# A change to a kernel

A Trainium2 kernel in raw Bass. Each change is traced through the code before it is run; then its result is given, and at the end why.

## The inputs

From the reference program:

~~~python
kernel_name = 'mk_flamingo_gated_d1_seqx_r4_c4e83a'
~~~

The reference program's inputs, by name, type and shape:

~~~text
x: float32 [8, 512, 256]
ctx_1024: float32 [8, 512, 256]
g_xattn: float32 [1]
g_ffn: float32 [1]
L0_xattn_Wq: float32 [256, 256]
L0_xattn_Wk: float32 [256, 256]
L0_xattn_Wv: float32 [256, 256]
L0_xattn_Wo: float32 [256, 256]
L0_ffn_Wg: float32 [256, 8]
L0_ffn_bg: float32 [8]
L0_ffn_W1: float32 [8, 256, 256]
L0_ffn_b1: float32 [8, 256]
L0_ffn_W2: float32 [8, 256, 256]
L0_ffn_b2: float32 [8, 256]
~~~

## The kernel

This version passes the check below. Parts that the changes do not touch are left out, as marked.

~~~python
from contextlib import ExitStack
import concourse.bass as bass
from concourse import mybir
ALU = mybir.AluOpType
ACT = mybir.ActivationFunctionType
AX = mybir.AxisListType
F32 = mybir.dt.float32
BF16 = mybir.dt.bfloat16
I32 = mybir.dt.int32
U32 = mybir.dt.uint32
P = 128
D = 256
KC = D // P
H = 16
EPS = 1e-5
T8 = 8
E = 8
DE = D + E
RING = 8
OUT = 4
EARLY = 2 * RING
SPREAD = 16 * T8
WARM = 7
LATE = 16 * (E // 2) * 3
W1 = KC * D + KC
W1_RING = 4
MEAN, RSTD, TOK = D + E, D + E + 1, D + E + 2
ROW = D + E + 4
C_ID, C_TRI, C_REV, C_BASE, C_TRI8 = 0, P, 2 * P, 2 * P + 8, 2 * P + 16
C_TOK = C_TRI8 + 64
C_NUM = C_TOK + 32
C_BLK = C_NUM + E * 32
C_END = C_BLK + 2
def wait(eng, sem, value):
    if isinstance(value, int) and value <= 0:
        return
    eng.wait_ge(sem, value)
# ... lines 38 to 43 left out
    def __init__(self, eng, sem, call, per_call):
        self.eng, self.sem, self.base, self.per, self.at = eng, sem, call * per_call, per_call, 0
# ... lines 46 to 53 left out
def flamingo_block(nc, x, x_t, ctx_t, g_x, g_f, w_kv, w_qg, w_o, wo_t, bg, w1b, w2, b2, consts, out):
    tokens = x.shape[0]
    tiles = tokens // P
    pairs = tiles // 2
    region = P + tokens
    blocks = tiles + E - 1
    last_pair = pairs - 1
    last_batch = pairs // 2 - 1
# ... lines 62 to 64 left out
    rows = nc.dram_tensor("routed_rows", (E * region, ROW), F32).ap()
    with ExitStack() as stack:
        def sb(name, shape, dt=F32):
            return stack.enter_context(nc.sbuf_tensor("sb_" + name, shape, dt))
        def ps(name, shape):
            return stack.enter_context(nc.psum_tensor("ps_" + name, shape, F32))
        def sem(name):
            return stack.enter_context(nc.semaphore(name))
# ... lines 73 to 76 left out
        wog = sb("wog", [P, KC, DE])
# ... lines 78 to 109 left out
        ot = sb("ot", [P, KC, 2, P])
# ... lines 111 to 156 left out
        to = ps("to", [P, 512])
        pr = ps("pr", [P, 1024])
        qo = ps("qo", [P, 1024])
# ... lines 160 to 163 left out
        def rows_of(j):
            return xs[j // 2][:, 2 * (j % 2):2 * (j % 2) + 2, :]
        def row_numbers(m):
            first = 4 if isinstance(m, int) and m == last_batch else 0
            return pos_i[:, first:first + 4]
        def rank_ps(m, first, end):
            bank = qo[:, 448:512] if isinstance(m, int) and m == last_batch else av
            return bank[:, first:end]
# ... lines 172 to 193 left out
        cn_done, ot_done, ot_out, wo_done = sem("cn_done"), sem("ot_done"), sem("ot_out"), sem("wo_done")
        res_step, res_var, res_pow = sem("res_step"), sem("res_var"), sem("res_pow")
        pick_step, oh_done, rank_done = sem("pick_step"), sem("oh_done"), sem("rank_done")
        pos_step, rank_read, pos_done = sem("pos_step"), sem("rank_read"), sem("pos_done")
        routed = sem("routed")
# ... lines 199 to 210 left out
        def slots(eng, pre, slot, end=None, first=2, last=2, step=2):
            pre()
            for k in range(first):
                slot(k, k % step, k // 2)
            with eng.Fori(0, (pairs - first - last) // step) as turn:
                for k in range(first, first + step):
                    slot(step * turn + k, k % step, step // 2 * turn + k // 2)
            for k in range(pairs - last, pairs - 2 if end else pairs):
                slot(k, k % step, k // 2)
            if end:
                end()
        def has(k, shift):
            return not isinstance(k, int) or 0 <= k + shift < pairs
        def block_slots(eng, slot, skew, first=EARLY):
            with eng.Fori(first // RING, blocks // RING) as turn:
                for q in range(RING):
                    slot(RING * turn + q, q, turn)
            for b in range(blocks - blocks % RING, blocks + skew):
                slot(b, b % RING, b // RING)
        def divide(eng, n):
            eng.wait_ge(om_done, n + 1)
            eng.wait_ge(rt_done, n + 1)
            wait(eng, ot_done, n)
            eng.tensor_tensor(cn[:].rearrange("p u h i -> p h u i"), om[:].rearrange("p h (u i) -> p h u i", u=2),
                              rt[:].rearrange("p (u i) -> p u i", u=2).unsqueeze(1).broadcast_to([P, H, 2, H]),
                              ALU.mult).then_inc(cn_done, 1)
        def landed(sems, q, t, ahead, count):
            return sems[(q + ahead) % 2], count * (t + (q + ahead) // 2 + 1)
# ... lines 239 to 241 left out
        def load_ct(eng, n, i):
            wait(eng, kv_done, n - 1 if not isinstance(n, int) or n > 1 else 0)
            eng.dma_start(ct[i][:].rearrange("p a b c -> p (a b c)"),
                          ctx_t[bass.ds(n, 1)].rearrange("a p f -> p (a f)")).then_inc(ct_in[i], 16)
        def load_xt(eng, n, i):
            wait(eng, q_done, n - 1 if not isinstance(n, int) or n > 1 else 0)
            eng.dma_start(xt[i][:].rearrange("p a b c -> p (a b c)"),
                          x_t[bass.ds(n, 1)].rearrange("a p f -> p (a f)")).then_inc(xt_in[i], 16)
# ... lines 250 to 253 left out
        def spread_v(eng, n, i, blocks_of):
            wait(eng, av_done, n - 1 if not isinstance(n, int) or n > 1 else 0)
            eng.wait_ge(yv_out, n + 1)
            for t in blocks_of:
# ... lines 258 to 260 left out
        def _(sp):
            def late_w2(e):
                sp.dma_start(w2_sb[:, bass.ds(e, 2)], w2[:, bass.ds(e, 2)]).then_inc(late_in, 16)
            def late_w1(e):
                sp.dma_start(w1_all[:, bass.ds(e, 2), :], w1b.rearrange("e p f -> p e f")[:, bass.ds(e, 2)]).then_inc(late_in, 16)
# ... lines 266 to 300 left out
            def fetch(b, q, turn):
                row = sp.value_load(tab[0:1, 0, bass.ds(b, 1)], min_val=0, max_val=(E - 1) * region + tokens)
                wait(sp, yf_done, b - RING + 1)
                sp.dma_start(xb[q], rows[bass.ds(row, P), :]).then_inc(xb_in[q], 16)
            sp.wait_ge(tab_done, 1)
            sp.wait_ge(routed, 32 * (last_pair - 3))
            for b in range(EARLY):
                fetch(b, b % RING, b // RING)
            sp.wait_ge(tab_done, 2)
            sp.wait_ge(routed, 32 * pairs)
            sp.wait_ge(pad_in, 16 * E // 2)
            block_slots(sp, fetch, 0)
# ... lines 313 to 315 left out
        def _(pe):
            def project_kv(n, i, s):
                for kc in range(KC):
                    last = pe.matmul(pr[:, s * 512:(s + 1) * 512], lhsT=ct[i][:, kc, s, :], rhs=wkv[:, :, kc, :],
                                     start=(kc == 0), stop=(kc == KC - 1))
                if s == 1:
                    last.then_inc(kv_done, 1)
            def project_first(v, s):
# ... lines 324 to 326 left out
                if s == 1:
                    last.then_inc((k0_done, kv_done)[v], 1)
            def project_264(src, w, dst, done, halves=(0, 1)):
                for s in halves:
                    for kc in range(KC):
                        last = pe.matmul(dst[:, s * 512:s * 512 + DE], lhsT=src[:, kc, s, :], rhs=w[:, kc, :],
                                         start=(kc == 0), stop=(kc == KC - 1))
                if 1 in halves:
                    last.then_inc(done, 1)
            def project_q(n, i):
                wait(pe, qn_done, n)
                wait(pe, res_step, 3 * (n - 3) + 1 if not isinstance(n, int) or n > 2 else 0)
                project_264(xt[i], wqg_c, qo, q_done)
            def project_q_last():
                pe.wait_ge(xt_in[1], 16 * (pairs // 2))
                pe.wait_ge(yk_out, pairs)
                pe.wait_ge(yv_out, pairs)
                project_264(xt[1], wqg_c, pr, q_done)
            def scores(n, i):
                pe.wait_ge(yq_out, n + 1)
# ... lines 347 to 355 left out
            def transpose_a(n):
                pe.wait_ge(exp_done, n + 1)
                wait(pe, at_out, n)
                for r in range(4):
                    last = pe.transpose(tr[:, r * P:(r + 1) * P], pe_x[:, r * P:(r + 1) * P], ident)
                last.then_inc(at_done, 1)
            def values(n, i, batch):
                pe.wait_ge(at_out, n + 1)
                wait(pe, om_done, n)
                if batch is not None:
                    pe.wait_ge(rank_read, 2 * batch + 2)
                for r in range(4):
# ... lines 368 to 374 left out
            def transpose_o(n):
                pe.wait_ge(cn_done, n + 1)
                wait(pe, ot_out, n)
                if isinstance(n, int) and n == 0:
                    pe.wait_ge(wog_ok, 1)
                for kc in range(KC):
                    for u in range(2):
                        q = (kc * 2 + u) * P
                        last = pe.transpose(to[:, q:q + P],
                                            cn[:, u, 8 * kc:8 * kc + 8, :].rearrange("p h i -> p (h i)"), ident)
                last.then_inc(ot_done, 1)
            def project_o(n):
                pe.wait_ge(ot_out, n + 1)
                pe.wait_ge(qn_done, n + 3)
                if isinstance(n, int) and n == 0:
                    pe.wait_ge(wog_ok, 1)
                project_264(ot, wog, qo, wo_done)
            def project_o_13(s):
                if s == 0:
                    pe.wait_ge(ot_out, last_pair - 1)
                    pe.wait_ge(res_step, 3 * (last_pair - 3) + 1)
                project_264(ot, wog, qo, wo_done, (s,))
            def project_o_14(s):
                if s == 0:
                    pe.wait_ge(ot_out, last_pair)
                    pe.wait_ge(qn_done, pairs)
                project_264(ot_14, wog, pr, wo_done, (s,))
            def project_o_15():
                pe.wait_ge(ot_out, pairs)
                pe.wait_ge(res_step, 3 * (last_pair - 2) + 1)
                project_264(ot, wog, qo, wo_done)
            def ranks(m):
                pe.wait_ge(oh_done, m + 1)
                if not isinstance(m, int) or m < last_batch:
                    pe.wait_ge(om_done, 2 * m + 3 if not isinstance(m, int) or m < last_batch - 1 else pairs)
                pe.matmul(rank_ps(m, 0, 5 * E), lhsT=tri[:], rhs=oh_b[:].rearrange("p s e -> p (s e)"), start=True, stop=False)
                for s in range(4):
                    last = pe.matmul(rank_ps(m, (s + 1) * E, 5 * E), lhsT=ones[:],
                                     rhs=oh_b[:, s].unsqueeze(1).broadcast_to([P, 4 - s, E]), start=False, stop=(s == 3))
                last.then_inc(rank_done, 1)
            def slot(k, q, t):
                pe.wait_ge(*landed(kb_in, q, t, 0, SPREAD))
                scores(k, q)
                if has(k, 2):
                    pe.wait_ge(*landed(ct_in, q, t, 2, 16))
                    pe.wait_ge(yk_out, k + 2)
                    pe.wait_ge(yv_out, k + 2)
                    project_kv(k + 2, q, 0)
                if has(k, -1):
                    transpose_o(k - 1)
                transpose_a(k)
                if has(k, 1):
                    pe.wait_ge(*landed(xt_in, q, t, 1, 16))
                    project_q(k + 1, 1 - q)
                batch = t - 1 if q == 1 and has(k, -3) else None
                if batch is not None:
                    ranks(batch)
                if has(k, 2):
                    project_kv(k + 2, q, 1)
                if has(k, -1):
                    project_o(k - 1)
                if isinstance(k, int) and k == 0:
                    wo_gates()
                pe.wait_ge(*landed(vb_in, q, t, 0, SPREAD))
                values(k, q, batch)
            def wo_gates():
                pe.wait_ge(wo_in, 32)
                for hc in range(KC):
                    for kc in range(KC):
                        last = pe.matmul(to[:, hc * E:(hc + 1) * E], lhsT=wo_sb[:, kc, hc * P:(hc + 1) * P],
# ... lines 445 to 450 left out
            def pre():
                warm()
                pe.wait_ge(ct_in[0], 16)
                pe.wait_ge(wkv_in[0], 16)
                for s in range(2):
                    project_first(0, s)
                pe.wait_ge(wq_in, 16)
                for kc in range(KC):
                    last = pe.matmul(qo[:, 0:DE], lhsT=mean_w[:], rhs=wqg[:, kc, :], start=(kc == 0), stop=(kc == KC - 1))
                last.then_inc(mean_done, 1)
                pe.wait_ge(wkv_in[1], 16)
                project_first(1, 0)
                pe.wait_ge(wqg_ok, 1)
                pe.wait_ge(xt_in[0], 16)
                project_q(0, 0)
                project_first(1, 1)
                pe.wait_ge(ct_in[1], 16)
                pe.wait_ge(yk_out, 1)
                project_kv(1, 1, 0)
                pe.wait_ge(yv_out, 1)
                project_kv(1, 1, 1)
                pe.wait_ge(cst_in, 16)
                pe.wait_ge(zero_ok, 1)
            def end():
                n = last_pair - 1
                pe.wait_ge(kb_in[0], SPREAD * (pairs // 2))
                scores(n, 0)
                project_q_last()
                transpose_o(n - 1)
                transpose_a(n)
                project_o_13(0)
                pe.wait_ge(vb_in[0], SPREAD * (pairs // 2))
                values(n, 0, None)
                pe.wait_ge(kb_in[1], SPREAD * (pairs // 2))
                scores(n + 1, 1)
                transpose_o(n)
                project_o_13(1)
                project_o_14(0)
                transpose_a(n + 1)
                project_o_14(1)
                pe.wait_ge(vb_in[1], SPREAD * (pairs // 2))
                values(n + 1, 1, None)
                pe.wait_ge(late_in, LATE)
                pe.wait_ge(tab_done, 1)
                transpose_b(0, 0)
                transpose_b(1, 1)
                layer1(0, 0, 0)
                transpose_o(n + 1)
                layer1(1, 1, 0)
                transpose_b(2, 0)
                ranks(last_batch - 1)
                project_o_15()
                layer2(0, 0)
                transpose_b(3, 1)
            def transpose_b(b, i):
                pe.wait_ge(xbn_done, b + 1)
                wait(pe, xbt_out, b - 1)
                if isinstance(b, int) and b == 0:
                    pe.wait_ge(res_step, 3 * (last_pair - 1) + 1)
                for kc in range(KC):
                    last = pe.transpose(x_t_ps[i][:, kc * P:(kc + 1) * P], xbn[i][:, kc * P:(kc + 1) * P], ident)
                last.then_inc(xbt_done, 1)
            def layer1(b, q, turn):
                i = q % 2
                pe.wait_ge(xbt_out, b + 1)
                pe.wait_ge(w1_done, b + 1)
                wait(pe, gelu_done, b - 1)
                for ic in range(KC):
                    for kc in range(KC):
                        last = pe.matmul(h_ps[i][:, ic * P:(ic + 1) * P],
                                         lhsT=w1_sb[q % W1_RING][:, kc * D + ic * P:kc * D + (ic + 1) * P],
                                         rhs=xbt[i][:, kc, :], start=(kc == 0), stop=(kc == KC - 1))
                last.then_inc(h_done, 1)
            def layer2(b, i):
                ex = pe.value_load(tab[0:1, 1, bass.ds(b, 1)], min_val=0, max_val=E - 1)
                pe.wait_ge(gelu_done, b + 1)
                wait(pe, yb_done, b - 1)
                if isinstance(b, int) and b == 0:
                    pe.wait_ge(rank_read, 2 * last_batch)
                if isinstance(b, int) and b == 1:
                    pe.wait_ge(ot_out, pairs)
                for ic in range(KC):
                    last = pe.matmul(y_ps[i], lhsT=ht[i][:, ic, :],
                                     rhs=w2_sb[:, bass.ds(ex, 1), ic, :].rearrange("p a d -> p (a d)"),
                                     start=(ic == 0), stop=(ic == KC - 1))
                last.then_inc(y_done, 1)
            def expert_slot(b, q, turn):
                i = q % 2
                known = isinstance(b, int)
                if not known or b < blocks:
                    layer1(b, q, turn)
                if not known or b > 0:
                    layer2(b - 1, 1 - i)
                if not known or b + 2 < blocks:
                    transpose_b(b + 2, i)
            slots(pe, pre, slot, end)
            for b in range(2, EARLY):
                if b == 5:
                    layer1(5, 5, 0)
                    pe.wait_ge(res_step, 3 * last_pair + 1)
                    ranks(last_batch)
                    layer2(4, 0)
                    transpose_b(7, 1)
                else:
                    expert_slot(b, b % RING, b // RING)
                if b == RING + 2:
                    pe.wait_ge(lap_done, 1)
                    pe.matmul(lap_ps, lhsT=ones[:], rhs=lap_d[:], start=True, stop=True).then_inc(lap_spread, 1)
            block_slots(pe, expert_slot, 1)
        @block.scalar
        def _(act):
            def scale_q(n, src=qo):
                act.wait_ge(q_done, n + 1)
                act.wait_ge(ln_pow, n + 1)
                wait(act, yq_out, n)
                act.copy(x_sb[:, bass.ds(2 * n, 2), D:DE], src[:].rearrange("p (s c) -> p s c", s=2)[:, :, D:DE])
                for s in range(2):
                    last = act.activation(q_n[:, s, :], src[:, 512 * s:512 * s + D], ACT.Copy, scale=rstd[:, s:s + 1])
                last.then_inc(qn_done, 1)
            def exps(n):
                act.wait_ge(sub_done, n + 1)
                act.activation(pe_x[:], pe_x[:], ACT.Exp, scale=float(H) ** -0.5).then_inc(exp_done, 1)
            def copy_at(n):
                act.wait_ge(at_done, n + 1)
                wait(act, av_done, n)
                act.copy(at[:, :, 0:3:2, :], tr[:].rearrange("p (a u i) -> p a u i", a=16, u=2)).then_inc(at_out, 1)
            def copy_ot(n, dst=ot):
                act.wait_ge(ot_done, n + 1)
                if dst is ot:
                    wait(act, wo_done, n if not isinstance(n, int) or n < last_pair else n - 1)
                act.copy(dst[:].rearrange("p k s (c t) -> p k (s c) t", c=4),
                         to[:].rearrange("p (k t b) -> p k b t", k=KC, b=T8)).then_inc(ot_out, 1)
            def slot(k, q, t):
                if has(k, 3):
                    load_ct(act, k + 3, 1 - q)
                if has(k, 2):
                    load_x(act, k + 2, q, 16 * (t + 1))
                    load_xt(act, k + 2, q)
                exps(k)
                if has(k, -1):
                    copy_ot(k - 1)
                copy_at(k)
                if has(k, 1):
                    scale_q(k + 1)
            def pre():
                for v in range(2):
                    act.dma_start(wkv[:, v], w_kv[v]).then_inc(wkv_in[v], 16)
                load_x(act, 0, 0, 0)
                act.wait_ge(const_step, 1)
                act.activation(gelu_0[:], mean_w[:, 0:2], ACT.Exp)
                load_x(act, 1, 1, 0)
                act.dma_start(wo_sb, w_o).then_inc(wo_in, 16)
                act.dma_start(wog[:, :, 0:D], wo_t).then_inc(wo_in, 16)
                act.dma_start(gates[:, 0:1], g_x.partition_broadcast(P)).then_inc(gate_in, 16)
                act.dma_start(gates[:, 1:2], g_f.partition_broadcast(P)).then_inc(gate_in, 16)
                act.dma_start(bg_sb[:], bg.partition_broadcast(P)).then_inc(gate_in, 16)
                act.wait_ge(zero_ok, 1)
                act.wait_ge(kb_clear[0], 1)
                spread_k(act, 0, 0, range(4))
                scale_q(0)
                load_ct(act, 2, 0)
                act.wait_ge(vb_clear[0], 1)
                spread_v(act, 0, 0, range(1, T8, 2))
                act.wait_ge(gate_in, 48)
                act.activation(tg[:], gates[:], ACT.Tanh).then_inc(tanh_ok, 1)
            def expert_slot(b, q, turn):
                i = q % 2
                known = isinstance(b, int)
                if not known or b < blocks:
                    gelu(b, q)
                if not known or b + 2 < blocks:
                    copy_xbt(b + 2, i)
                if not known and q == RING - W1_RING + 1:
                    act.wait_ge(tab_done, 2)
                if not known or b + 3 < blocks:
                    copy_w1(b + 3, q + 3)
            def copy_w1(b, q):
# ... lines 628 to 642 left out
            def end():
                n = last_pair - 1
                exps(n)
                copy_ot(n - 1)
                copy_at(n)
                scale_q(n + 1, pr)
                spread_v(act, n + 1, 1, range(1, T8, 2))
                copy_ot(n, ot_14)
                exps(n + 1)
                copy_at(n + 1)
                act.activation(gelu_0[:], tg[:], ACT.Gelu)
                act.wait_ge(tab_done, 1)
# ... lines 655 to 664 left out
            copy_w1(3, 3)
            for b in range(1, RING):
                expert_slot(b, b, 0)
            block_slots(act, expert_slot, 0, RING)
        @block.vector
        def _(dve):
# ... lines 671 to 682 left out
            def turn_k(n, i):
                dve.wait_ge(kv_done, n + 1)
                dve.transpose(y_k[i][:].rearrange("p (t j) -> p j t", j=H),
                              pr[:].rearrange("p (s v h j) -> p v j s h", s=2, v=2, h=H)[:, 0]).then_inc(yk_out, 1)
            def turn_v(n, i):
                dve.transpose(y_v[i][:].rearrange("p (t h) -> p h t", h=H),
                              pr[:].rearrange("p (s v h j) -> p v h s j", s=2, v=2, h=H)[:, 1]).then_inc(yv_out, 1)
            def turn_first(v):
                dve.wait_ge((k0_done, kv_done)[v], 1)
                part = pr[:, 512 * v:512 * v + 512]
                if v == 0:
                    dve.transpose(y_k[0][:].rearrange("p (t j) -> p j t", j=H),
                                  part.rearrange("p (s h j) -> p j s h", s=2, h=H)).then_inc(yk_out, 1)
                else:
                    dve.transpose(y_v[0][:].rearrange("p (t h) -> p h t", h=H),
                                  part.rearrange("p (s h j) -> p h s j", s=2, h=H)).then_inc(yv_out, 1)
# ... lines 699 to 703 left out
            def scores_of():
                return so[:].rearrange("p (t j) -> p t j", j=H)
            def largest(n):
                dve.wait_ge(score_done, n + 1)
                dve.tensor_reduce(mx[:], scores_of(), AX.X, ALU.max).then_inc(max_done, 1)
            def shift(n):
                wait(dve, at_done, n)
                dve.wait_ge(max_done, n + 1)
                dve.tensor_tensor(pe_x[:].rearrange("p (t j) -> p t j", j=H), scores_of(),
                                  mx[:].unsqueeze(2).broadcast_to([P, 32, H]), ALU.subtract).then_inc(sub_done, 1)
            def sums(n):
                dve.wait_ge(exp_done, n + 1)
                dve.tensor_reduce(sm[:], pe_x[:].rearrange("p (t j) -> p t j", j=H), AX.X, ALU.add).then_inc(sum_done, 1)
            def invert(n):
                dve.wait_ge(sum_done, n + 1)
                wait(dve, rt_done, n)
                dve.reciprocal(rs[:].rearrange("p (r s c) -> p r c s", r=4, s=2),
                               sm[:].rearrange("p (r c s) -> p r c s", r=4, s=2)).then_inc(inv_done, 1)
            def turn_inverse(n):
                dve.wait_ge(inv_done, n + 1)
                wait(dve, cn_done, n)
                dve.transpose(rt[:], rs[:]).then_inc(rt_done, 1)
            def turn_o(n):
                wait(dve, cn_done, n)
                dve.wait_ge(av_done, n + 1)
                dve.transpose(om[:], av[:].rearrange("p (t h) -> p h t", h=H)).then_inc(om_done, 1)
            def residual(n, j, src=qo):
                wait(dve, routed, 32 * (n - 3) if not isinstance(n, int) or n > 3 else 0)
                if isinstance(n, int) and n == 0:
                    dve.wait_ge(tanh_ok, 1)
                dve.wait_ge(wo_done, n + 1)
                dve.scalar_tensor_tensor(rows_of(j)[:, :, 0:DE], src[:].rearrange("p (s c) -> p s c", s=2)[:, :, 0:DE],
                                         tg[:, 0:1], x_sb[:, bass.ds(2 * n, 2), :], ALU.mult, ALU.add).then_inc(res_step, 1)
            def stats_1(n, j):
                dve.wait_ge(res_step, 3 * n + 1)
                for s in range(2):
                    last = dve.bn_stats(st1[:, s, :], rows_of(j)[:, s, 0:D])
                last.then_inc(res_step, 1)
            def stats_2(n, j):
                wait_apart(dve, res_step, 3 * n + 2, passed_dve)
                for s in range(2):
                    last = dve.bn_aggr(rows_of(j)[:, s, MEAN:RSTD + 1], st1[:, s, :])
                last.then_inc(res_step, 1)
            def wide(ap):
                return ap.unsqueeze(1).broadcast_to([P, 4, E])
            def deep(ap):
                return ap.unsqueeze(2).broadcast_to([P, 4, E])
            def pick_1(m, xs):
                dve.wait_ge(res_pow, 2 * m + 2)
                dve.tensor_tensor(lg[:], xs[:, :, D:DE], deep(xs[:, :, RSTD]), ALU.mult).then_inc(pick_step, 1)
                dve.tensor_copy(xs[:, :, TOK], cst[:, bass.ds(C_TOK + 4 * m, 4)])
            def pick_2(m):
                dve.wait_ge(pick_step, 6 * m + 1)
                dve.tensor_tensor(lg[:], lg[:], wide(bg_sb[:]), ALU.add).then_inc(pick_step, 1)
            def pick_3(m):
                dve.wait_ge(pick_step, 6 * m + 2)
                dve.tensor_reduce(lm[:], lg[:], AX.X, ALU.max).then_inc(pick_step, 1)
            def pick_4(m):
                dve.wait_ge(pick_step, 6 * m + 3)
                dve.tensor_tensor(le[:], lg[:], deep(lm[:]), ALU.is_equal).then_inc(pick_step, 1)
            def pick_5(m):
                dve.wait_ge(pick_step, 6 * m + 4)
                dve.tensor_tensor(le[:], le[:], wide(cst[:, C_REV:C_REV + E]), ALU.mult).then_inc(pick_step, 1)
            def pick_6(m):
                dve.wait_ge(pick_step, 6 * m + 5)
                dve.tensor_reduce(lw[:], le[:], AX.X, ALU.max).then_inc(pick_step, 1)
            def pick_7(m):
                dve.wait_ge(pick_step, 6 * m + 6)
                wait(dve, rank_done, m)
                dve.tensor_tensor(oh_b[:, 0:4, :], le[:], deep(lw[:]), ALU.is_equal).then_inc(oh_done, 1)
            def read_ranks(m):
                dve.wait_ge(rank_done, m + 1)
                dve.tensor_tensor(rb[:], rank_ps(m, 0, 4 * E).rearrange("p (s e) -> p s e", s=4), wide(base[:]), ALU.add).then_inc(rank_read, 1)
            def place_1(m):
                dve.wait_ge(rank_read, 2 * m + 1)
                dve.tensor_tensor(base[:], rank_ps(m, 4 * E, 5 * E), base[:], ALU.add).then_inc(rank_read, 1)
                dve.tensor_tensor(rb[:], rb[:], oh_b[:, 0:4, :], ALU.mult).then_inc(pos_step, 1)
            def place_2(m):
                dve.wait_ge(pos_step, 2 * m + 1)
                dve.tensor_reduce(pos[:], rb[:], AX.X, ALU.add).then_inc(pos_step, 1)
            def place_3(m):
                dve.wait_ge(pos_step, 2 * m + 2)
                if not isinstance(m, int) or m < last_batch:
                    wait(dve, routed, 64 * m)
                dve.tensor_copy(row_numbers(m), pos[:]).then_inc(pos_done, 1)
            b_num, b_rows = cst[:, C_BLK:C_BLK + 1], cst[:, C_BLK + 1:C_BLK + 2]
            def tab_wait(which, step):
                dve.wait_ge(tab_step, 8 * which + step)
            def tab_1(which, batches_placed):
                dve.wait_ge(rank_read, 2 * batches_placed)
                dve.tensor_scalar(fin[:], base[:], -float(P), None, ALU.add)
                dve.scalar_tensor_tensor(nbm[:], base[:].unsqueeze(2).broadcast_to([P, E, 32]), (1.0 - P, 0.0)[which],
                                         cst[:, C_NUM:C_NUM + E * 32].rearrange("p (e m) -> p e m", e=E),
                                         ALU.add, ALU.is_gt).then_inc(tab_step, 1)
            def tab_2(which):
                tab_wait(which, 1)
                dve.tensor_reduce(nb[:], nbm[:], AX.X, ALU.add).then_inc(tab_step, 1)
            def tab_2b():
                tab_wait(1, 2)
                dve.tensor_tensor(nb[:], nb[:], taken[:], ALU.subtract).then_inc(left_done, 1)
                dve.wait_ge(left_done, 1)
            def tab_3(which):
                tab_wait(which, 2)
                dve.scalar_tensor_tensor(org[:], nb[:], float(P), start[:] if which else cst[:, C_BASE:C_BASE + E],
                                         ALU.mult, ALU.add)
                dve.tensor_tensor(cmm[:], nb[:].unsqueeze(1).broadcast_to([P, E, E]),
                                  cst[:, C_TRI8:C_TRI8 + 64].rearrange("p (a b) -> p a b", a=E), ALU.mult).then_inc(tab_step, 1)
            def tab_4(which):
                tab_wait(which, 3)
                dve.tensor_reduce(cum[:, 0, :], cmm[:], AX.X, ALU.add).then_inc(tab_step, 1)
            def tab_5(which):
                tab_wait(which, 4)
                dve.tensor_scalar(past[:], cum[:, 0, :], b_num, None, ALU.is_le)
                dve.scalar_tensor_tensor(org[:], cum[:, 0, :], -float(P), org[:], ALU.mult, ALU.add)
                dve.tensor_tensor(cum[:, 1, :], cum[:, 0, :], nb[:], ALU.subtract).then_inc(tab_step, 1)
            def tab_6(which):
                tab_wait(which, 5)
                dve.tensor_tensor(slack[:], org[:], fin[:], ALU.subtract)
                dve.tensor_reduce(tab_f[:, 1, 0:1], past[:], AX.X, ALU.add)
                dve.scalar_tensor_tensor(at_row[:], org[:], b_rows, fin[:], ALU.add, ALU.min)
                dve.scalar_tensor_tensor(mine[:], cum[:, 1, :], b_num, past[:], ALU.is_le, ALU.subtract).then_inc(tab_step, 1)
            def tab_7(which):
                tab_wait(which, 6)
                dve.tensor_scalar(tab_f[:, 1, 0:1], tab_f[:, 1, 0:1], float(E - 1), None, ALU.min)
                dve.tensor_tensor(at_row[:], at_row[:], mine[:], ALU.mult).then_inc(tab_step, 1)
            def tab_8(which):
                tab_wait(which, 7)
                dve.tensor_reduce(tab_f[:, 0, 0:1], at_row[:], AX.X, ALU.add).then_inc(tab_step, 1)
            def tab_9(which):
                tab_wait(which, 8)
                dve.transpose(tab_t[:].rearrange("p a b -> p (a b)"),
                              tab_f[:].rearrange("p a b -> p (a b)")).then_inc(turned, 1)
            def tab_10(which):
                dve.wait_ge(turned, which + 1)
                first, count = ((0, EARLY), (EARLY, 32))[which]
                dve.tensor_copy(tab[:, :, first:first + count], tab_t[:, :, 0:count]).then_inc(tab_done, 1)
            def taken_1():
                tab_wait(0, 5)
                dve.tensor_scalar(cum_e[:], cum[:], float(EARLY), None, ALU.min).then_inc(taken_step, 1)
            def taken_2():
                dve.wait_ge(taken_step, 1)
                dve.tensor_tensor(taken[:], cum_e[:, 0, :], cum_e[:, 1, :], ALU.subtract).then_inc(taken_step, 1)
            def taken_3():
                dve.wait_ge(taken_step, 2)
                dve.scalar_tensor_tensor(start[:], taken[:], float(P), cst[:, C_BASE:C_BASE + E],
                                         ALU.mult, ALU.add).then_inc(taken_step, 1)
            def lap_1():
                dve.wait_ge(tab_done, 2)
                dve.scalar_tensor_tensor(past[:], slack[:], b_rows, mine[:], ALU.add, ALU.mult).then_inc(lap_step, 1)
            def lap_2():
                dve.wait_ge(lap_step, 1)
                dve.tensor_reduce(lap[:], past[:], AX.X, ALU.add).then_inc(lap_step, 1)
            def lap_3():
                dve.wait_ge(lap_step, 2)
                dve.tensor_scalar(lap_d[:], cst[:, C_ID:C_ID + 32], lap[:], None, ALU.mult).then_inc(lap_done, 1)
            def lap_4():
                dve.wait_ge(lap_spread, 1)
                dve.tensor_scalar(skip[:, EARLY:EARLY + 32], lap_ps, b_num, 2.0 * tokens, ALU.is_gt, ALU.mult).then_inc(lap_step, 1)
            def norm_b(b, q, turn):
                i = q % 2
                dve.wait_ge(xb_in[q], 16 * (turn + 1))
                wait(dve, xbt_done, b - 1)
                dve.tensor_scalar(xbn[i][:], xb[q][:, 0:D], xb[q][:, MEAN:MEAN + 1], xb[q][:, RSTD:RSTD + 1],
                                  ALU.subtract, ALU.mult).then_inc(xbn_done, 1)
# ... lines 868 to 877 left out
            def slot(k, c, t):
                batch = t - 1 if c % 2 == 1 and has(k, -3) else None
                q = c % 2
                j1, j2, rows_b = (c - 1) % 4, (c - 2) % 4, xs[(c - 3) % 4 // 2]
                if has(k, -1):
                    turn_o(k - 1)
                if has(k, -2):
                    stats_1(k - 2, j2)
                    stats_2(k - 2, j2)
                largest(k)
                shift(k)
                sums(k)
                if batch is not None:
                    pick_1(batch, rows_b)
                invert(k)
                if batch is not None:
                    pick_2(batch)
                turn_inverse(k)
                if batch is not None:
                    pick_3(batch)
                    pick_4(batch)
# ... lines 899 to 901 left out
                if has(k, 1):
                    turn_q(k + 1)
                if batch is not None:
                    read_ranks(batch)
                    place_1(batch)
                if has(k, 2):
                    stats_x_1(k + 2, q, t + 1)
                if batch is not None:
                    place_2(batch)
                    place_3(batch)
                if has(k, 2):
# ... lines 913 to 916 left out
                    turn_v(k + 2, q)
                if isinstance(k, int) and k == 0:
                    setup_late()
                if has(k, -1):
                    residual(k - 1, j1)
            def end():
                n, m = last_pair - 1, last_batch - 1
                turn_o(n - 1)
                stats_1(n - 2, (n - 2) % 4)
                stats_2(n - 2, (n - 2) % 4)
                largest(n)
                shift(n)
                tab_1(0, m)
                sums(n)
                tab_2(0)
                invert(n)
                tab_3(0)
                turn_inverse(n)
                tab_4(0)
                tab_5(0)
                turn_q(n + 1)
                tab_6(0)
                tab_7(0)
                turn_o(n)
                divide(dve, n)
                tab_8(0)
                tab_9(0)
                tab_10(0)
                largest(n + 1)
                shift(n + 1)
                taken_1()
                residual(n - 1, (n - 1) % 4)
                taken_2()
                stats_1(n - 1, (n - 1) % 4)
                taken_3()
                stats_2(n - 1, (n - 1) % 4)
                sums(n + 1)
                norm_b(0, 0, 0)
                invert(n + 1)
                norm_b(1, 1, 0)
                turn_inverse(n + 1)
                residual(n, n % 4, pr)
                pick_1(m, xs[m % 2])
                stats_1(n, n % 4)
                pick_2(m)
                stats_2(n, n % 4)
                pick_3(m)
                pick_4(m)
                pick_5(m)
                pick_6(m)
                turn_o(n + 1)
                pick_7(m)
                divide(dve, n + 1)
                norm_b(2, 2, 0)
                read_ranks(m)
                place_1(m)
                norm_b(3, 3, 0)
                place_2(m)
                residual(n + 1, (n + 1) % 4)
                place_3(m)
                stats_1(n + 1, (n + 1) % 4)
                stats_2(n + 1, (n + 1) % 4)
            def wait_k(q, t):
                dve.wait_ge(*landed(kb_in, q, t, 0, SPREAD))
            def wait_v(q, t):
                dve.wait_ge(*landed(vb_in, q, t, 0, SPREAD))
            def pre():
                dve.memset(mean_w[:], 1.0 / D).then_inc(const_step, 1)
                dve.memset(neg_half[:], -0.5)
                dve.memset(ones[:], 1.0)
                dve.memset(y_q[:, :, 1, :], 0.0)
                dve.memset(at[:, :, 1, :], 0.0).then_inc(zero_ok, 1)
                dve.memset(kb[0][:].rearrange("p t f -> p (t f)"), 0.0).then_inc(kb_clear[0], 1)
                for i in range(2):
                    dve.memset(xs[i][:, :, TOK + 1], 0.0)
                dve.memset(oh_b[:, 4, :], 0.0)
                dve.memset(tab_f[:], 0.0)
                dve.memset(skip[:], 0.0)
                dve.memset(pad_row[:], 0.0).then_inc(const_step, 1)
                turn_first(0)
                dve.wait_ge(wq_in, 16)
                dve.wait_ge(mean_done, 1)
                dve.tensor_tensor(wqg_c[:], wqg[:], qo[:, 0:DE].unsqueeze(1).broadcast_to([P, KC, DE]),
                                  ALU.subtract).then_inc(wqg_ok, 1)
                stats_x_1(0, 0, 0)
                stats_x_2(0)
                turn_first(1)
                stats_x_1(1, 1, 0)
                stats_x_2(1)
                turn_q(0)
                turn_k(1, 1)
                turn_v(1, 1)
                dve.wait_ge(cst_in, 16)
                dve.tensor_copy(tri[:], cst[:, C_TRI:C_TRI + P])
                dve.wait_ge(const_step, 2)
                dve.tensor_copy(base[:], cst[:, C_BASE:C_BASE + E])
                dve.memset(pad_row[:, TOK:TOK + 1], 2.0 * tokens).then_inc(consts_ok, 1)
            def setup_late():
                dve.wait_ge(wo_in, 32)
                dve.wait_ge(wog_done, 1)
                dve.tensor_copy(wog[:, :, D:DE], to[:, 0:KC * E].rearrange("p (c e) -> p c e", c=KC)).then_inc(wog_ok, 1)
            def expert_slot(b, q, turn):
                known = isinstance(b, int)
                if not known or b + 3 < blocks:
                    norm_b(b + 3, (q + 3) % RING, turn + (q + 3) // RING)
                if not known or b > 0:
                    finish(b - 1, (q - 1) % RING, RING // OUT * turn + (q - 1) // OUT)
            slots(dve, pre, slot, end, first=6, step=4)
            dve.wait_ge(late_in, LATE)
            m = last_batch
            expert_slot(1, 1, 0)
            pick_1(m, xs[m % 2])
            pick_2(m)
            pick_3(m)
            pick_4(m)
            expert_slot(2, 2, 0)
            pick_5(m)
            pick_6(m)
            pick_7(m)
            expert_slot(3, 3, 0)
            expert_slot(4, 4, 0)
            read_ranks(m)
            place_1(m)
            tab_1(1, m + 1)
            place_2(m)
            tab_2(1)
            place_3(m)
            expert_slot(5, 5, 0)
            tab_2b()
            tab_3(1)
            tab_4(1)
            tab_5(1)
            expert_slot(6, 6, 0)
            tab_6(1)
            tab_7(1)
            expert_slot(7, 7, 0)
            tab_8(1)
            tab_9(1)
            tab_10(1)
            for b in range(RING, EARLY):
                if b == RING + 1:
                    lap_1()
                    lap_2()
                    lap_3()
                if b == RING + 4:
                    lap_4()
                expert_slot(b, b % RING, b // RING)
            dve.wait_ge(lap_step, 3)
            block_slots(dve, expert_slot, 1)
        @block.gpsimd
        def _(pool):
            def pow_x(n):
                wait(pool, qn_done, n)
                wait_apart(pool, ln_step, 2 * n + 2, passed_pool)
                pool.tensor_scalar(ve[:], mv[:, :, 1], EPS, None, ALU.add).then_inc(ln_var, 1)
                pool.wait_ge(ln_var, n + 1)
                pool.tensor_tensor(rstd[:], ve[:], neg_half[:], ALU.pow).then_inc(ln_pow, 1)
            def pow_x1(n, j):
                wait(pool, res_pow, n)
                wait_apart(pool, res_step, 3 * n + 3, passed_pool)
                pool.tensor_scalar(ve1[:], rows_of(j)[:, :, RSTD], EPS, None, ALU.add).then_inc(res_var, 1)
                pool.wait_ge(res_var, n + 1)
                pool.tensor_tensor(rows_of(j)[:, :, RSTD], ve1[:], neg_half[:], ALU.pow).then_inc(res_pow, 1)
            def route_tile(j, s, batch):
                c = 2 * (j % 2) + s
                pool.indirect_dma_start(rows, bass.IndirectOffsetOnAxis(ap=row_numbers(batch)[:, c:c + 1], axis=0),
                                        rows_of(j)[:, s, :], None).then_inc(routed, 16)
            def route(j, batch):
                wait_apart(pool, pos_done, batch + 1, passed_pool)
                for s in range(2):
                    route_tile(j, s, batch)
            def route_nth(batch, i):
                if i == 0:
                    wait_apart(pool, pos_done, batch + 1, passed_pool)
                route_tile(2 * (batch % 2) + i // 2, i % 2, batch)
            def slot(k, c, t):
                if has(k, -1):
                    divide(pool, k - 1)
                if has(k, -2):
                    pow_x1(k - 2, (c - 2) % 4)
                if has(k, -4):
                    route(c, t - 2)
                if has(k, 2):
                    pow_x(k + 2)
            def end():
                n, m = last_pair - 1, last_batch - 1
                divide(pool, n - 1)
                for j in range(2):
                    route(2 * ((m - 1) % 2) + j, m - 1)
                pow_x1(n - 2, (n - 2) % 4)
                pow_x1(n - 1, (n - 1) % 4)
                pow_x1(n, n % 4)
                route_nth(m, 0)
                route_nth(m, 1)
                pow_x1(n + 1, (n + 1) % 4)
            def pre():
                pool.memset(vb[0][:].rearrange("p t f -> p (t f)"), 0.0).then_inc(vb_clear[0], 1)
                pool.memset(kb[1][:].rearrange("p t f -> p (t f)"), 0.0).then_inc(kb_clear[1], 1)
                pool.wait_ge(zero_ok, 1)
                pow_x(0)
                pool.memset(vb[1][:].rearrange("p t f -> p (t f)"), 0.0).then_inc(vb_clear[1], 1)
                pow_x(1)
            def store(b, q, turn):
                j = q % OUT
                wait_apart(pool, yf_done, b + 1, passed_pool)
                pool.indirect_dma_start(out, bass.IndirectOffsetOnAxis(ap=tok_i[j][:, 0:1], axis=0),
                                        yf[j], None, bounds_check=tokens - 1, oob_is_err=False).then_inc(stored[j], 16)
            slots(pool, pre, slot, end, first=4, last=4, step=4)
            for b in range(EARLY):
                store(b, b % RING, b // RING)
                if b < 2:
                    route_nth(last_batch - 1, 2 + b)
                elif b == 4:
                    route_nth(last_batch, 0)
                    route_nth(last_batch, 1)
                elif b in (5, 6):
                    route_nth(last_batch, b - 3)
            block_slots(pool, store, 0)
def kernel(x, ctx_1024, g_xattn, g_ffn, L0_xattn_Wq, L0_xattn_Wk, L0_xattn_Wv, L0_xattn_Wo, L0_ffn_Wg,
           L0_ffn_bg, L0_ffn_W1, L0_ffn_b1, L0_ffn_W2, L0_ffn_b2):
    import concourse.bacc as bacc
    import numpy as np
    from concourse.bass_utils import run_bass_kernel_spmd
    a = {k: np.asarray(v) for k, v in locals().items() if k in (
        "x", "ctx_1024", "g_xattn", "g_ffn", "L0_xattn_Wq", "L0_xattn_Wk", "L0_xattn_Wv", "L0_xattn_Wo",
        "L0_ffn_Wg", "L0_ffn_bg", "L0_ffn_W1", "L0_ffn_b1", "L0_ffn_W2", "L0_ffn_b2")}
    shape = a["x"].shape
    tokens = shape[0] * shape[1]
    tiles = tokens // P
    pairs = tiles // 2
    region = P + tokens
    def chunked(w):
        return np.moveaxis(w.reshape(w.shape[:-2] + (KC, P, w.shape[-1])), -3, -2)
    ctx_t = a["ctx_1024"].reshape(P, pairs, 2, KC, P).transpose(1, 4, 3, 2, 0).reshape(pairs, P, KC * 2 * P)
    x_t = a["x"].reshape(P, pairs, 2, KC, P).transpose(1, 4, 3, 2, 0).reshape(pairs, P, KC * 2 * P)
    w_kv = np.stack([chunked(a["L0_xattn_Wk"].T), chunked(a["L0_xattn_Wv"].T)])
    w_qg = chunked(np.concatenate([a["L0_xattn_Wq"].T, a["L0_ffn_Wg"]], axis=1))
# ... lines 1154 to 1175 left out
    aps = [nc.dram_tensor(k, v.shape, mybir.dt.from_np(v.dtype), kind="ExternalInput").ap() for k, v in ins.items()]
    out = nc.dram_tensor("out_rows", (tokens, D), F32, kind="ExternalOutput").ap()
# ... lines 1178 to 1181 left out
~~~

## The check

Each version is built for the chip and then run in the instruction-level simulator with its race detector on. The run must end, and the outputs must be finite and agree with the reference within bounds. A version can fail by a data race, a semaphore race, a deadlock, NaN or inf, wrong values, a read of memory that it has not written, or a refusal by the build. The simulator fills memory that was never written with NaN and refuses most reads of bytes that still belong to an earlier tile.

## Change 1, to the kernel above

~~~diff
--- before.py
+++ after.py
@@ -399,10 +399,11 @@
                     pe.wait_ge(ot_out, last_pair)
                     pe.wait_ge(qn_done, pairs)
                 project_264(ot_14, wog, pr, wo_done, (s,))
-            def project_o_15():
-                pe.wait_ge(ot_out, pairs)
-                pe.wait_ge(res_step, 3 * (last_pair - 2) + 1)
-                project_264(ot, wog, qo, wo_done)
+            def project_o_15(s):
+                if s == 0:
+                    pe.wait_ge(ot_out, pairs)
+                    pe.wait_ge(res_step, 3 * (last_pair - 2) + 1)
+                project_264(ot, wog, qo, wo_done, (s,))
             def ranks(m):
                 pe.wait_ge(oh_done, m + 1)
                 if not isinstance(m, int) or m < last_batch:
@@ -422,10 +423,10 @@
                     project_kv(k + 2, q, 0)
                 if has(k, -1):
                     transpose_o(k - 1)
-                transpose_a(k)
                 if has(k, 1):
                     pe.wait_ge(*landed(xt_in, q, t, 1, 16))
                     project_q(k + 1, 1 - q)
+                transpose_a(k)
                 batch = t - 1 if q == 1 and has(k, -3) else None
                 if batch is not None:
                     ranks(batch)
@@ -498,8 +499,9 @@
                 transpose_o(n + 1)
                 layer1(1, 1, 0)
                 transpose_b(2, 0)
+                project_o_15(0)
                 ranks(last_batch - 1)
-                project_o_15()
+                project_o_15(1)
                 layer2(0, 0)
                 transpose_b(3, 1)
             def transpose_b(b, i):
@@ -545,15 +547,15 @@
                     transpose_b(b + 2, i)
             slots(pe, pre, slot, end)
             for b in range(2, EARLY):
-                if b == 5:
-                    layer1(5, 5, 0)
+                if b == 4:
+                    layer1(4, 4, 0)
+                    layer2(3, 1)
                     pe.wait_ge(res_step, 3 * last_pair + 1)
                     ranks(last_batch)
-                    layer2(4, 0)
-                    transpose_b(7, 1)
+                    transpose_b(6, 0)
                 else:
                     expert_slot(b, b % RING, b // RING)
-                if b == RING + 2:
+                if b == RING + 4:
                     pe.wait_ge(lap_done, 1)
                     pe.matmul(lap_ps, lhsT=ones[:], rhs=lap_d[:], start=True, stop=True).then_inc(lap_spread, 1)
             block_slots(pe, expert_slot, 1)
@@ -589,9 +591,9 @@
                 exps(k)
                 if has(k, -1):
                     copy_ot(k - 1)
-                copy_at(k)
                 if has(k, 1):
                     scale_q(k + 1)
+                copy_at(k)
             def pre():
                 for v in range(2):
                     act.dma_start(wkv[:, v], w_kv[v]).then_inc(wkv_in[v], 16)
@@ -944,37 +946,37 @@
                 tab_10(0)
                 largest(n + 1)
                 shift(n + 1)
-                taken_1()
                 residual(n - 1, (n - 1) % 4)
-                taken_2()
                 stats_1(n - 1, (n - 1) % 4)
-                taken_3()
+                sums(n + 1)
                 stats_2(n - 1, (n - 1) % 4)
-                sums(n + 1)
+                invert(n + 1)
+                residual(n, n % 4, pr)
                 norm_b(0, 0, 0)
-                invert(n + 1)
                 norm_b(1, 1, 0)
                 turn_inverse(n + 1)
-                residual(n, n % 4, pr)
+                stats_1(n, n % 4)
+                turn_o(n + 1)
+                divide(dve, n + 1)
+                stats_2(n, n % 4)
                 pick_1(m, xs[m % 2])
-                stats_1(n, n % 4)
+                norm_b(2, 2, 0)
                 pick_2(m)
-                stats_2(n, n % 4)
+                taken_1()
                 pick_3(m)
+                taken_2()
                 pick_4(m)
+                taken_3()
                 pick_5(m)
                 pick_6(m)
-                turn_o(n + 1)
                 pick_7(m)
-                divide(dve, n + 1)
-                norm_b(2, 2, 0)
+                norm_b(3, 3, 0)
                 read_ranks(m)
                 place_1(m)
-                norm_b(3, 3, 0)
+                residual(n + 1, (n + 1) % 4)
                 place_2(m)
-                residual(n + 1, (n + 1) % 4)
+                stats_1(n + 1, (n + 1) % 4)
                 place_3(m)
-                stats_1(n + 1, (n + 1) % 4)
                 stats_2(n + 1, (n + 1) % 4)
             def wait_k(q, t):
                 dve.wait_ge(*landed(kb_in, q, t, 0, SPREAD))
@@ -1027,9 +1029,9 @@
             expert_slot(1, 1, 0)
             pick_1(m, xs[m % 2])
             pick_2(m)
+            expert_slot(2, 2, 0)
             pick_3(m)
             pick_4(m)
-            expert_slot(2, 2, 0)
             pick_5(m)
             pick_6(m)
             pick_7(m)
@@ -1037,28 +1039,32 @@
             expert_slot(4, 4, 0)
             read_ranks(m)
             place_1(m)
-            tab_1(1, m + 1)
             place_2(m)
-            tab_2(1)
             place_3(m)
             expert_slot(5, 5, 0)
+            tab_1(1, m + 1)
+            tab_2(1)
+            expert_slot(6, 6, 0)
             tab_2b()
             tab_3(1)
             tab_4(1)
+            expert_slot(7, 7, 0)
             tab_5(1)
-            expert_slot(6, 6, 0)
             tab_6(1)
-            tab_7(1)
-            expert_slot(7, 7, 0)
-            tab_8(1)
-            tab_9(1)
-            tab_10(1)
-            for b in range(RING, EARLY):
-                if b == RING + 1:
+            for b in range(RING, RING + 2):
+                expert_slot(b, b % RING, b // RING)
+                if b == RING:
+                    tab_7(1)
+                    tab_8(1)
+                else:
+                    tab_9(1)
+                    tab_10(1)
+            for b in range(RING + 2, EARLY):
+                if b == RING + 3:
                     lap_1()
                     lap_2()
                     lap_3()
-                if b == RING + 4:
+                if b == RING + 6:
                     lap_4()
                 expert_slot(b, b % RING, b // RING)
             dve.wait_ge(lap_step, 3)
@@ -1107,8 +1113,8 @@
                 pow_x1(n - 1, (n - 1) % 4)
                 pow_x1(n, n % 4)
                 route_nth(m, 0)
+                pow_x1(n + 1, (n + 1) % 4)
                 route_nth(m, 1)
-                pow_x1(n + 1, (n + 1) % 4)
             def pre():
                 pool.memset(vb[0][:].rearrange("p t f -> p (t f)"), 0.0).then_inc(vb_clear[0], 1)
                 pool.memset(kb[1][:].rearrange("p t f -> p (t f)"), 0.0).then_inc(kb_clear[1], 1)
@@ -1124,13 +1130,10 @@
             slots(pool, pre, slot, end, first=4, last=4, step=4)
             for b in range(EARLY):
                 store(b, b % RING, b // RING)
-                if b < 2:
-                    route_nth(last_batch - 1, 2 + b)
-                elif b == 4:
-                    route_nth(last_batch, 0)
-                    route_nth(last_batch, 1)
-                elif b in (5, 6):
-                    route_nth(last_batch, b - 3)
+                if b in (1, 2):
+                    route_nth(last_batch - 1, 1 + b)
+                elif b in (4, 5, 6, 7):
+                    route_nth(last_batch, b - 4)
             block_slots(pool, store, 0)
 def kernel(x, ctx_1024, g_xattn, g_ffn, L0_xattn_Wq, L0_xattn_Wk, L0_xattn_Wv, L0_xattn_Wo, L0_ffn_Wg,
            L0_ffn_bg, L0_ffn_W1, L0_ffn_b1, L0_ffn_W2, L0_ffn_b2):
~~~

### Trace

1. Hunks in order.
- `project_o_15(s)`: last output projection split by half. Touches `qo` banks 0 and 1, `ot`, `wo_done`.
- PE `slot`: `project_q(k+1)` moves ahead of `transpose_a(k)`. Touches `qo`, `tr`.
- PE `end`: `project_o_15(0)`, `ranks(last_batch - 1)`, `project_o_15(1)`.
- PE early blocks: `ranks(last_batch)` moves from b=5 to b=4. The `lap_ps` matmul moves from after b=10 to after b=12.
- ACT `slot`: `scale_q(k+1)` ahead of `copy_at(k)`.
- DVE `end`: reordering of residual, stats, pick, taken, norm and place.
- DVE after `slots`: `pick_3`/`pick_4` after slot 2, `tab_*(1)` spread to slot 9, `lap_*` two slots later.
- Pool: `pow_x1(n+1)` between the two routes; the routes of the last two batches come after later stores.

2. The split. `project_264` increments only under `if 1 in halves`, so call (0) adds 0 and call (1) adds 1. The total of `wo_done` is still `pairs`. The waits sit under s == 0, which is issued first. `res_step >= 3 * (last_pair - 2) + 1` is `residual(n-1)`, the last reader of `qo`, with n = last_pair-1; `residual(n, ..., pr)` reads `pr`. Each half opens and closes its own group in its own 2 KiB bank. `ranks(last_batch - 1)` in between goes to `av`, since m < last_batch. No accumulation bits are shared.

3. Can `project_o_15(0)` ahead of `ranks` block? It needs `ot_out = pairs`, so `copy_ot(n+1)`, whose `transpose_o(n+1)` is issued earlier on PE. That copy's own wait is `wo_done >= n`, met by `project_o_13(1)`. The ACT tail around it is left out, but it previously passed with `ranks` first. For a cycle, ACT would need something from `ranks` before that copy. `rank_done` feeds DVE's `read_ranks`, whose consumers include `layer2(0)` and the second table, and both come after the old `project_o_15` too. No cycle on the printed lines.

4. Main loop swap. First trip k=0: PE `project_q(1)` waits `qn_done >= 1`, from `scale_q(0)` in ACT `pre`; the residual wait is 0. ACT: `exps(0)`, `scale_q(1)` with `q_done >= 2` and `ln_pow >= 2` (pool `pre`), then `copy_at(0)`. Middle trip k=6: `project_q(7)` waits `qn_done >= 7` and `res_step >= 13`, the latter being `residual(4)` at the end of DVE slot 5. That needs `wo_done >= 5`, from `project_o(4)` in PE slot 5. ACT `scale_q(7)` needs `ln_pow >= 8`, from `pow_x(7)` in pool slot 5. Nothing in slot 5 needs `copy_at(6)` or `transpose_a(6)`. Last ordinary trip k=last_pair-2: `project_q(last_pair-1)` has the same form. `project_o(k-1)` still waits `qn_done >= k+2` before it overwrites `qo`.

5. Are `tr` and `pe_x` still guarded? `transpose_a` waits `exp_done >= n+1` and `at_out >= n`; `shift(n+1)` waits `at_done >= n+1`; `values(n)` waits `at_out >= n+1`. These travel with their functions. The turn of `q_n` is also kept by `yq_out >= n` in `scale_q`.

6. DVE `end`, counts of `res_step`. New order: `residual(n-1)` 3(n-1)+1, `stats_1(n-1)` +2, `stats_2(n-1)` +3, `residual(n)` 3n+1, `stats_1(n)`, `stats_2(n)`, `residual(n+1)`, `stats_1(n+1)`, `stats_2(n+1)`. The sequence is identical to the old one, so `st1` and the pool's waits keep their meaning. `wait_apart` is left out; its targets are unchanged.

7. `residual(n, pr)` now comes before `norm_b(0)`. It needs `wo_done >= n+1`, from `project_o_14(1)`. PE reaches that after `transpose_a(n+1)`, which needs `exps(n+1)`, which needs `shift(n+1)`, earlier on DVE. `project_o_14(0)` needs `ot_out >= last_pair`, from `copy_ot(n, ot_14)`, fed by the already issued `divide(dve, n)`. `transpose_b(0, 0)`, which needs `norm_b(0)`, is later on PE. So this one is free.

8. `turn_o(n+1)` waits `av_done >= pairs`; `values(n+1, 1, None)` sits before all `transpose_b` and needs `om_done >= n+1`, from `turn_o(n)`. `pick_1(m)` stands before `norm_b(2)` and waits `res_pow >= 2m+2 = n`. That is `pow_x1(n-1)`, fed by `stats_2(n-1)`; the pool is not waiting on `pos_done >= m+1` until after `pow_x1(n)`. `norm_b(2)` needs `xbt_done >= 1`, and `norm_b(3)` needs 2. Both transposes precede PE's `transpose_b(2, 0)` wait. Then `pick_7`, `ranks`, `read_ranks`.

9. `residual(n+1)` before `place_2(m)`: needs `wo_done = pairs`, and `project_o_15(1)` follows `ranks` with no further wait. Its `routed >= 32*(n-2)` is reached by batch m-1, routed before the pool's `pow_x1(n-2)`. Pool then: `route_nth(m, 0)` waits `place_3(m)`; `pow_x1(n+1)` waits `stats_2(n+1)`; neither DVE step waits on the other route.

10. Do the `taken_*` moves lose a value? `cum` is rewritten only by `tab_4(1)` and `tab_5(1)`, much later. `taken_3` precedes `pick_5`, and `pick_6` waits on `pick_5`'s increment. On DVE's in-order queue that lies behind `taken_3`; `tab_2b` and `tab_3(1)` read far later still.

11. PE b=4: `layer1(4)`, `layer2(3, 1)`, the wait on `residual(last_pair)`, `ranks(last_batch)`, `transpose_b(6, 0)`. Indices match `expert_slot(4)`. `ranks` needs `oh_done = last_batch+1`, from `pick_7` before DVE slot 3. DVE slots 1 and 2 need only y 0 and 1. DVE slot 4 needs y_done 4 (layer2(3), ahead of ranks) and, for `norm_b(7)`, `xbt_done >= 6`, reached at PE slot 3. `read_ranks` follows slot 4. At b=5 the ordinary slot supplies `layer2(4, 0)` and `transpose_b(7, 1)`. The bank `qo[:, 448:512]` is free by `res_step >= 3*last_pair+1`.

12. Pool routes: batch last-1 gets i = 2, 3 at b = 1, 2; the last batch gets i = 0..3 at b = 4..7. Each tile goes once, and i = 0 carries the wait on `pos_done`. `store(4)` needs `finish(4)` in DVE slot 5, after `place_3`. `store(7)` needs slot 8. The last batch uses `pos_i[:, 4:8]`, so the late routes of batch m keep their columns.

13. Table 2: `tab_1(1)` waits `rank_read`, then each `tab_wait` meets its predecessor; `tab_10(1)` follows slot 9. ACT waits `tab_done >= 2` at b=13, before `copy_w1(16)`. SP's fetch(16) serves `norm_b(16)` in DVE slot 13, and also needs all routes (after store 7) and `yf_done >= 9` (slot 9). PE's first `tab` read at column 16 is in slot 17, behind `w1_done >= 18`.

14. Lap: `lap_3` before DVE slot 11; PE waits after slot 12, whose `transpose_b(14)` needs `norm_b(14)` from DVE slot 11. `lap_4` stands before slot 14; DVE slot 13's `finish(12)` needs PE slot 13, after the lap matmul, which is already released. `lap_step` reaches 3 before block 16 is finished. The location of `lap_ps` is left out.

15. Weighing: no count, index or guard is lost. The riskiest new access is `project_o_15(0)` writing `qo` bank 0 early, closed by `pe.wait_ge(res_step, 3 * (last_pair - 2) + 1)`. The residual risk lies in the unprinted ACT tail, `wait_apart` and PSUM aliases. The forecast is a pass.

Verdict before the run: it passes the check (chance of passing: 88 in 100).

### Result

The version failed with a semaphore race.

~~~text
SemaphoreRace: DVE (I-4457) waits for semaphore $165 routed >= 352, which can be met by Pool (I-5731) (incremented it to 336), Pool (I-5734) (incremented it to 352) and also by Pool (I-5739) (incremented it to 368), Pool (I-5742) (incremented it to 384): on hardware the wait may pass after either.
~~~

## Trying a fix

The message's 352 is `32 * (n - 3)` for `residual(n, n % 4, pr)`, which gives n = 14 and 16 pairs. Each `route_tile` adds 16, so Pool's 336 and 352 are pair 10 and 368 and 384 are pair 11; both belong to batch 5, routed back to back in `end`. Pair 11's early engine completions can fill the count before pair 10 has finished. Before the change, `norm_b(0)` stood ahead of this residual: its `xb_in` follows SP's wait for `32 * (last_pair - 3)` = 384, so all four increments had landed. Moving the residual ahead of `norm_b(0)` removed that order, and `place_3(m)`, which also waits for 384, comes later. The wait must count the whole batch. Raising it keeps the move, whereas swapping the calls would undo it. `residual(n + 1)` already counts 384.

~~~diff
--- before.py
+++ after.py
@@ -731,5 +731,8 @@
                 dve.transpose(om[:], av[:].rearrange("p (t h) -> p h t", h=H)).then_inc(om_done, 1)
             def residual(n, j, src=qo):
-                wait(dve, routed, 32 * (n - 3) if not isinstance(n, int) or n > 3 else 0)
+                if isinstance(n, int) and n == last_pair - 1:
+                    dve.wait_ge(routed, 32 * (n - 2))
+                else:
+                    wait(dve, routed, 32 * (n - 3) if not isinstance(n, int) or n > 3 else 0)
                 if isinstance(n, int) and n == 0:
                     dve.wait_ge(tanh_ok, 1)
~~~

At 384 the wait counts all of batches 0 to 5. The next increments, from batch 6, need `place_3(6)`, later on DVE, so they are ordered after the wait. No cycle appears: Pool needs only `divide(pool, 13)` and the positions from slot 13 to issue both pairs. No total changes. The remaining risk is another fault hidden behind this one, in the reordered tail or in unprinted PSUM aliases. Chance of passing: 85 in 100.

The patched version passed the check.

The run confirms that raising this wait to 384 clears the race, and no second fault appeared; the patched version was not run on a chip. "The wait must count the whole batch" is too strong: 352 behind `norm_b(0)` also passed in the original kernel. The patch cures the fault and keeps the early residual, giving up only its overlap with pair 11's routes. No other printed `residual` needs the same mend.

## Why change 1 failed

A wait for at least a count is safe against a further increment that may still be outstanding if that increment is ordered after the wait, or after the increments that the wait counted; it races when the increment is ordered after neither and can meet the wait in place of one that it counted. The message shows a case with neither. Before the change, `norm_b(0)` protected these lines by putting the wait behind every increment issued so far.

A chip could be harmed too (not run). The Trainium skill's DMA page says that with two DMAs in flight on one semaphore, a later DMA's early engine completions can fill the count. Then `residual(14)` could overwrite `rows_of(2)` while pair 10's rows are still being read.

The trace in hindsight. Step 7 went wrong. It traced only `wo_done >= n+1` for the moved `residual(n, pr)` and closed with "So this one is free". It never visited the function's first line, the wait on `routed`, nor asked what `norm_b(0)` had guaranteed beyond feeding `transpose_b(0, 0)`.

Step 9 did look at `routed` for `residual(n+1)`, but only at whether the count is reached. That wait is in fact sound, because the following increment needs `place_3(m)`, which comes after it on DVE; the step did not give this reason. Step 15's "no count, index or guard is lost" is false: a guard was lost by reordering, with no wait line edited. The patched version puts the guard into the wait itself.

To carry over. When a wait on a shared DMA semaphore moves ahead of another wait on the same engine, list what the overtaken wait implied transitively. Then check that no unordered increment beyond the waited value can be in flight, not only that the value is reached.
